# Rework of the shared-block accumulation order, the row-sum schedule and the raw-slot release in a four-layer GNN kernel

A Trainium2 kernel in raw Bass, reviewed for correctness before it was run.

## The reference

~~~python
import numpy as np
import jax
import jax.numpy as jnp
def _softmax(x, axis=-1):
    return jax.nn.softmax(x, axis=axis)
def _gelu(x):
    return jax.nn.gelu(x, approximate=True)
def _silu(x):
    return jax.nn.silu(x)
def _sigmoid(x):
    return jax.nn.sigmoid(x)
def _layernorm(x, axis=-1, eps=1e-05):
    m = jnp.mean(x, axis=axis, keepdims=True)
    v = jnp.var(x, axis=axis, keepdims=True)
    return (x - m) / jnp.sqrt(v + eps)
def _scatter_add(tgt, idx, src, axis=0):
    return tgt.at[idx].add(src)
def _segment_sum(src, seg, n):
    return jax.ops.segment_sum(src, seg, n)
kernel_name = 'mk_adj_resnorm_d4_adj_r2_033fe9'
def setup_inputs(seed: int=0):
    np.random.seed(seed)
    _w = jnp.asarray
    def _rec_inputs():
        import jax
        import jax.numpy as jnp
        _gk = jax.random.key(seed)
        x = -0.000929 + 1 * jax.random.normal(jax.random.fold_in(_gk, 1), (4096, 128), jnp.float32)
        _w = (1.0 + jnp.arange(4096, dtype=jnp.float32)) ** (-0.5)
        _w = _w / _w.mean()
        _pij = jnp.clip(0.00195312 * _w[:, None] * _w[None, :], 0.0, 1.0)
        _a = jax.random.uniform(jax.random.fold_in(_gk, 2), (4096, 4096)) < _pij
        _a = jnp.logical_or(_a, jnp.eye(4096, dtype=bool))
        _af = _a.astype(jnp.float32)
        _af = _af * jax.random.uniform(jax.random.fold_in(_gk, 3), (4096, 4096), jnp.float32, 0.05, 1)
        adj = _af
        return (x, adj)
    x, adj = _rec_inputs()
    def _L0_gnn_setup():
        import jax, jax.numpy as jnp
        import numpy as np
        NEG_SLOPE = 0.01
        N_U, N_V = (4096, 4096)
        U_F, V_F = (128, 128)
        HIDS = [128, 128]
        NUM_ROUNDS = 3
        def _glorot(key, fan_in, fan_out):
            lim = np.sqrt(6.0 / (fan_in + fan_out)).astype(np.float32)
            return jax.random.uniform(key, (fan_in, fan_out), jnp.float32, -lim, lim)
        def _mlp(x, W1, b1, W2, b2, W3, b3):
            a = jax.nn.leaky_relu
            x = a(x @ W1 + b1, NEG_SLOPE)
            x = a(x @ W2 + b2, NEG_SLOPE)
            return a(x @ W3 + b3, NEG_SLOPE)
        key = jax.random.key(seed)
        ks = jax.random.split(key, 12)
        inp = {'u_node_feats': jax.random.normal(ks[0], (N_U, U_F), jnp.float32), 'v_node_feats': jax.random.normal(ks[1], (N_V, V_F), jnp.float32), 'uv_adj_mat': jax.random.uniform(ks[2], (N_V, N_U), jnp.float32), 'vu_adj_mat': jax.random.uniform(ks[3], (N_U, N_V), jnp.float32)}
        dims_uv = [U_F] + HIDS + [V_F]
        dims_vu = [V_F] + HIDS + [U_F]
        k = 4
        for tag, dims in (('uv', dims_uv), ('vu', dims_vu)):
            for i in range(3):
                inp[f'{tag}_W{i + 1}'] = _glorot(ks[k], dims[i], dims[i + 1])
                k += 1
                inp[f'{tag}_b{i + 1}'] = jnp.zeros((dims[i + 1],), jnp.float32)
        return inp
    _L0_gnn_all = _L0_gnn_setup()
    _L0_gnn_in = {k: v for k, v in _L0_gnn_all.items() if k in ('v_node_feats', 'uv_W1', 'uv_b1', 'uv_W2', 'uv_b2', 'uv_W3', 'uv_b3', 'vu_W1', 'vu_b1', 'vu_W2', 'vu_b2', 'vu_W3', 'vu_b3')}
    del _L0_gnn_all
    def _L1_gnn_setup():
        import jax, jax.numpy as jnp
        import numpy as np
        N = 4096
        IN_DIM = 128
        OUT_DIM = 128
        key = jax.random.key(seed)
        k1, k2, k3, k4 = jax.random.split(key, 4)
        X = jax.random.normal(k1, (N, IN_DIM), dtype=jnp.float32)
        A = jax.random.uniform(k2, (N, N), dtype=jnp.float32)
        limit = float(np.sqrt(6.0 / (IN_DIM + OUT_DIM)))
        W = jax.random.uniform(k3, (OUT_DIM, IN_DIM), dtype=jnp.float32, minval=-limit, maxval=limit)
        b = jnp.zeros((OUT_DIM,), dtype=jnp.float32)
        return {'X': X, 'A': A, 'W': W, 'b': b}
    _L1_gnn_all = _L1_gnn_setup()
    _L1_gnn_in = {k: v for k, v in _L1_gnn_all.items() if k in ('W', 'b')}
    del _L1_gnn_all
    def _L2_gnn_setup():
        import jax, jax.numpy as jnp
        import numpy as np
        N = 8192
        C = 128
        F = 128
        key = jax.random.key(seed)
        k1, k2, k3, k4 = jax.random.split(key, 4)
        X = jax.random.normal(k1, (N, C), dtype=jnp.float32)
        adj = jax.random.uniform(k2, (N, N), dtype=jnp.float32)
        W = jax.random.normal(k3, (C, F), dtype=jnp.float32) * 0.05
        b = jax.random.normal(k4, (F,), dtype=jnp.float32) * 0.05
        return {'X': X, 'adj': adj, 'W': W, 'b': b}
    _L2_gnn_all = _L2_gnn_setup()
    _L2_gnn_in = {k: v for k, v in _L2_gnn_all.items() if k in ('W', 'b')}
    del _L2_gnn_all
    def _L3_gnn_setup():
        import jax, jax.numpy as jnp
        import numpy as np
        N, E, D = (4096, 4096, 128)
        key = jax.random.key(seed)
        k1, k2 = jax.random.split(key)
        X = jax.random.normal(k1, (N, D), dtype=jnp.float32)
        H = jax.random.uniform(k2, (N, E), dtype=jnp.float32)
        return {'X': X, 'H': H}
    _L3_gnn_all = _L3_gnn_setup()
    _L3_gnn_in = {k: v for k, v in _L3_gnn_all.items() if k in ()}
    del _L3_gnn_all
    return {'x': x, 'adj': adj, 'L0_gnn_v_node_feats': _L0_gnn_in['v_node_feats'], 'L0_gnn_uv_W1': _L0_gnn_in['uv_W1'], 'L0_gnn_uv_b1': _L0_gnn_in['uv_b1'], 'L0_gnn_uv_W2': _L0_gnn_in['uv_W2'], 'L0_gnn_uv_b2': _L0_gnn_in['uv_b2'], 'L0_gnn_uv_W3': _L0_gnn_in['uv_W3'], 'L0_gnn_uv_b3': _L0_gnn_in['uv_b3'], 'L0_gnn_vu_W1': _L0_gnn_in['vu_W1'], 'L0_gnn_vu_b1': _L0_gnn_in['vu_b1'], 'L0_gnn_vu_W2': _L0_gnn_in['vu_W2'], 'L0_gnn_vu_b2': _L0_gnn_in['vu_b2'], 'L0_gnn_vu_W3': _L0_gnn_in['vu_W3'], 'L0_gnn_vu_b3': _L0_gnn_in['vu_b3'], 'L1_gnn_W': _L1_gnn_in['W'], 'L1_gnn_b': _L1_gnn_in['b'], 'L2_gnn_W': _L2_gnn_in['W'], 'L2_gnn_b': _L2_gnn_in['b']}
def reference(x, adj, L0_gnn_v_node_feats, L0_gnn_uv_W1, L0_gnn_uv_b1, L0_gnn_uv_W2, L0_gnn_uv_b2, L0_gnn_uv_W3, L0_gnn_uv_b3, L0_gnn_vu_W1, L0_gnn_vu_b1, L0_gnn_vu_W2, L0_gnn_vu_b2, L0_gnn_vu_W3, L0_gnn_vu_b3, L1_gnn_W, L1_gnn_b, L2_gnn_W, L2_gnn_b):
    import jax
    import jax.numpy as jnp
    def _L0_gnn_ref(u_node_feats, v_node_feats, uv_adj_mat, vu_adj_mat, uv_W1, uv_b1, uv_W2, uv_b2, uv_W3, uv_b3, vu_W1, vu_b1, vu_W2, vu_b2, vu_W3, vu_b3):
        import jax, jax.numpy as jnp
        import numpy as np
        NEG_SLOPE = 0.01
        N_U, N_V = (4096, 4096)
        U_F, V_F = (128, 128)
        HIDS = [128, 128]
        NUM_ROUNDS = 3
        def _glorot(key, fan_in, fan_out):
            lim = np.sqrt(6.0 / (fan_in + fan_out)).astype(np.float32)
            return jax.random.uniform(key, (fan_in, fan_out), jnp.float32, -lim, lim)
        def _mlp(x, W1, b1, W2, b2, W3, b3):
            a = jax.nn.leaky_relu
            x = a(x @ W1 + b1, NEG_SLOPE)
            x = a(x @ W2 + b2, NEG_SLOPE)
            return a(x @ W3 + b3, NEG_SLOPE)
        u, v = (u_node_feats, v_node_feats)
        for _ in range(NUM_ROUNDS):
            v = _mlp(uv_adj_mat @ u, uv_W1, uv_b1, uv_W2, uv_b2, uv_W3, uv_b3)
            u = _mlp(vu_adj_mat @ v, vu_W1, vu_b1, vu_W2, vu_b2, vu_W3, vu_b3)
        return v
    def _L1_gnn_ref(X, A, W, b):
        import jax, jax.numpy as jnp
        import numpy as np
        N = 4096
        IN_DIM = 128
        OUT_DIM = 128
        A_hat = A + jnp.eye(A.shape[0], dtype=A.dtype)
        degree = A_hat.sum(axis=1)
        d_inv_sqrt = degree ** (-0.5)
        d_inv_sqrt = jnp.where(jnp.isinf(d_inv_sqrt), 0.0, d_inv_sqrt)
        A_norm = d_inv_sqrt[:, None] * A_hat * d_inv_sqrt[None, :]
        h = A_norm @ X
        return h @ W.T + b
    def _L2_gnn_ref(X, adj, W, b):
        import jax, jax.numpy as jnp
        import numpy as np
        N = 8192
        C = 128
        F = 128
        adj_hat = adj + jnp.eye(adj.shape[0], dtype=adj.dtype)
        d_inv_sqrt = 1.0 / jnp.sqrt(jnp.sum(adj_hat, axis=1))
        adj_norm = adj_hat * d_inv_sqrt[:, None] * d_inv_sqrt[None, :]
        out = adj_norm @ (X @ W) + b
        return jax.nn.relu(out)
    def _L3_gnn_ref(X, H):
        import jax, jax.numpy as jnp
        import numpy as np
        N, E, D = (4096, 4096, 128)
        msg = jnp.matmul(H.T, X)
        inv_deg = 1.0 / H.sum(axis=0)
        inv_deg = jnp.where(jnp.isinf(inv_deg), 0.0, inv_deg)
        return msg * inv_deg[:, None]
    x = _layernorm(x + _L0_gnn_ref(x, L0_gnn_v_node_feats, adj, adj, L0_gnn_uv_W1, L0_gnn_uv_b1, L0_gnn_uv_W2, L0_gnn_uv_b2, L0_gnn_uv_W3, L0_gnn_uv_b3, L0_gnn_vu_W1, L0_gnn_vu_b1, L0_gnn_vu_W2, L0_gnn_vu_b2, L0_gnn_vu_W3, L0_gnn_vu_b3), axis=-1)
    x = _layernorm(x + _L1_gnn_ref(x, adj, L1_gnn_W, L1_gnn_b), axis=-1)
    x = _layernorm(x + _L2_gnn_ref(x, adj, L2_gnn_W, L2_gnn_b), axis=-1)
    x = _layernorm(x + _L3_gnn_ref(x, adj), axis=-1)
    return x
_drawn_inputs = setup_inputs
def setup_inputs(seed=0):
    import zlib
    import numpy as np
    out = dict(_drawn_inputs(seed))
    spreads = {'L0_gnn_uv_b1': (0.0, 0.287),
     'L0_gnn_uv_b2': (0.0, 0.1),
     'L0_gnn_uv_b3': (0.0, 0.1),
     'L0_gnn_vu_b1': (0.0, 0.58),
     'L0_gnn_vu_b2': (0.0, 0.447),
     'L0_gnn_vu_b3': (0.0, 0.322),
     'L1_gnn_b': (0.0, 0.1)}
    factors = {}
    for name, (base, spread) in spreads.items():
        noise = np.random.default_rng([zlib.crc32(name.encode()), seed]).standard_normal(out[name].shape)
        drawn = base * np.exp(spread * noise) if base else spread * noise
        out[name] = jnp.asarray(drawn.astype(out[name].dtype))
    for name, factor in factors.items():
        out[name] = (out[name] * factor).astype(out[name].dtype)
    return out
~~~

## The kernel before

This version passed the check below.

Parts that the change does not touch are left out, as marked.

~~~python
from contextlib import ExitStack
from collections import namedtuple
import concourse.bass as bass
from concourse import mybir
NODES, FEATURES = 4096, 128
P = 128
BLOCK = 512
BLOCKS = NODES // BLOCK
HALF = BLOCKS // 2
TILES = BLOCK // P
NODE_TILES = NODES // P
GRANULE_TILES = 2
GRANULE = GRANULE_TILES * BLOCK
GRANULES_PER_BLOCK = TILES // GRANULE_TILES
RAW_SLOTS = 4
SPLIT_SLOTS = 4
LEAD = 3
ADJ_T = NODES // (TILES * BLOCK)
ADJ = ADJ_T + BLOCKS * BLOCKS
ROWS, LO_ROW = 64, 32
LN_EPS = 1e-5
LEAK = 0.01
MLP_U, MLP_LAST, CONV_1, CONV_2, HYPER = range(5)
KINDS = [MLP_U, MLP_U, MLP_U, MLP_U, MLP_LAST, CONV_1, CONV_2, HYPER]
FIRST_NORMED = BLOCKS * KINDS.index(MLP_LAST)
FIRST_SCALED = BLOCKS * KINDS.index(CONV_1)
DEGREE_TURN = FIRST_NORMED
Group = namedtuple("Group", "sweep second first_out step own shared counted adds_partial")
GROUPS = [
    Group(0, 0, 0, +1, (0, 1, 2, 3, 4, 5, 6, 7), (), (), False),
    Group(0, 1, 4, +1, (4, 5, 6, 7), (0, 1, 2, 3), (2, 3, 6, 7), False),
    Group(1, 0, 7, -1, (4, 5, 6, 7), (), (), True),
    Group(1, 1, 3, -1, (0, 1, 2, 3), (7, 6, 5, 4), (2, 3, 4, 5), False),
    Group(2, 0, 0, +1, (3, 2, 1, 0), (), (), True),
    Group(2, 1, 4, +1, (5, 4, 6, 7), (1, 0, 2, 3), (2, 3, 4, 5), False),
    Group(3, 0, 7, -1, (4, 5, 6, 7), (), (), True),
    Group(3, 1, 3, -1, (1, 0, 2, 3), (6, 7, 5, 4), (2, 3, 6, 7), False),
    Group(4, 0, 0, +1, (3, 2, 1, 0), (), (), True),
    Group(4, 1, 4, +1, (4, 5, 6, 7), (0, 1, 2, 3), (), False),
    Group(5, 0, 7, -1, (4, 5, 6, 7), (), (), True),
    Group(5, 1, 3, -1, (0, 1, 2, 3), (7, 6, 5, 4), (), False),
    Group(6, 0, 0, +1, (3, 2, 1, 0), (), (), True),
    Group(6, 1, 4, +1, (0, 1, 2, 3, 4, 5, 6, 7), (), (), False),
    Group(7, 0, 7, -1, (0, 1, 2, 3, 4, 5, 6, 7), (), (), False),
    Group(7, 1, 3, -1, (0, 1, 2, 3, 4, 5, 6, 7), (), (), False),
]
def blocks_of(group):
    if not group.shared:
        return group.own
    return tuple(b for pair in zip(group.own, group.shared) for b in pair)
def granules_of(group):
    return GRANULES_PER_BLOCK * len(blocks_of(group))
def before(group, count):
    return sum(HALF * count(g) for g in GROUPS[:GROUPS.index(group)])
Turn = namedtuple("Turn", "group i n out tails fresh last granules granule0 block0")
Tail = namedtuple("Tail", "kind n out sweep stage")
ALL, FIRST, SECOND = range(3)
LONG_TAILS = (MLP_LAST,)
def turn_of(group, i, last=False):
    sweep, per_turn = group.sweep, granules_of(group)
    fresh = isinstance(i, int) and i == 0 and not group.second
    first_of_group = isinstance(i, int) and i == 0
    n = BLOCKS * sweep + HALF * group.second + i
    out = group.first_out + group.step * i
    tails = []
    if fresh:
        if sweep:
            tails.append(Tail(KINDS[sweep - 1], n - 1, out, sweep - 1, ALL))
    else:
        kind = KINDS[sweep]
        split = kind in LONG_TAILS
        second_turn = isinstance(i, int) and i == 1 and not group.second
        if split and not second_turn and (not group.second or first_of_group):
            tails.append(Tail(kind, n - 2, out - 2 * group.step, sweep, SECOND))
        tails.append(Tail(kind, n - 1, out - group.step, sweep, FIRST if split and not group.second else ALL))
    return Turn(group, i, n, out, tails, fresh, last, per_turn,
                before(group, granules_of) + i * per_turn,
                before(group, lambda g: len(blocks_of(g))) + i * len(blocks_of(group)))
# ... lines 79 to 110 left out
OWN, FRESH_OWN = 5, 10
def steps_at(turn, places, order, k):
    return [(tail, step) for tail in turn.tails for step in order if places(turn, tail).get(step) == k]
VECTOR_STEPS = {MLP_U: 0, MLP_LAST: 12, CONV_1: 15, CONV_2: 16, HYPER: 15}
# ... lines 115 to 117 left out
def gnn_stack(nc, stream, weights, mlp_biases, last_biases, conv_biases, constants, out):
    f32, f32r = mybir.dt.float32, mybir.dt.float32r
    ALU, ACT, AX = mybir.AluOpType, mybir.ActivationFunctionType, mybir.AxisListType
    ds = bass.ds
    ctx = ExitStack()
    with ctx:
        def sb(name, shape, dt=f32):
            return ctx.enter_context(nc.sbuf_tensor(name, shape, dt))
        def bank_pair(name):
            return ctx.enter_context(nc.psum_tensor(name, [P, 2 * BLOCK], f32))
        def bank(name):
            return ctx.enter_context(nc.psum_tensor(name, [P, BLOCK], f32))
        def sem(name):
            return ctx.enter_context(nc.semaphore(name))
# ... lines 132 to 182 left out
        ident_r = sb("ident_r", [P, 2 * P], f32r)
        ones = sb("ones", [P, 1])
        pool_scratch = sb("pool_scratch", [P, 1])
        acc = bank_pair("acc")
        part = bank_pair("part")
        dense = [bank("dense0"), bank("dense1")]
        natural = bank("natural")
        degree_sums = bank("degree_sums")
        raw_loaded = [sem(f"raw_loaded{k}") for k in range(RAW_SLOTS)]
        x_loaded = [sem(f"x_loaded{k}") for k in range(BLOCKS)]
        constants_loaded = sem("constants_loaded")
        constants_hi = sem("constants_hi")
        constants_ready = sem("constants_ready")
        ones_set = sem("ones_set")
        hi_done = sem("hi_done")
        lo_done = sem("lo_done")
        granule_used = sem("granule_used")
        row_added = sem("row_added")
        evacuated = sem("evacuated")
        part_free = sem("part_free")
        dense_done = [sem(f"dense_done{k}") for k in range(2)]
        pre_ready = [sem(f"pre_ready{k}") for k in range(3)]
        act_ready = [sem(f"act_ready{k}") for k in range(3)]
        natural_done = sem("natural_done")
        u_hi_ready = sem("u_hi_ready")
        u_ready = sem("u_ready")
        own_ready = sem("own_ready")
        scale_out_ready = sem("scale_out_ready")
        scale_in_ready = sem("scale_in_ready")
        x_bias_ready = sem("x_bias_ready")
        var_ready = sem("var_ready")
        root_ready = sem("root_ready")
        rstd_ready = sem("rstd_ready")
        normed = sem("normed")
        saved = sem("saved")
        vector_step = sem("vector_step")
        degree_step = sem("degree_step")
        x_hi_ready = sem("x_hi_ready")
        x_split = sem("x_split")
        degree_summed = sem("degree_summed")
        degree_safe_ready = sem("degree_safe_ready")
        degree_root_ready = sem("degree_root_ready")
        degrees_ready = sem("degrees_ready")
        out_stored = sem("out_stored")
        def cols(block):
            return ds(block * BLOCK, BLOCK)
        def tile(t):
            return slice(t * P, (t + 1) * P)
        def bank_of(pair, n):
            return pair[:, ds((n & 1) * BLOCK, BLOCK)]
        def part_turn(turn):
            return before(turn.group, lambda g: 1 if g.shared else 0) + turn.i
        def partial_cols(turn):
            low = HALF if max(turn.group.first_out, turn.group.first_out + turn.group.step) >= HALF else 0
            return cols(turn.out - low)
        def has_own(turn):
            return KINDS[turn.group.sweep] in (CONV_1, CONV_2)
        def is_counted(turn, k):
            return k < turn.granules and k // GRANULES_PER_BLOCK in turn.group.counted
        CONSTANTS = 16 * (4 + TILES + 1)
        block = ctx.enter_context(nc.Block())
        @block.sync
        def _(sp):
            def load_x(c):
                sp.dma_start(x_res[:, c * BLOCK:(c + 1) * BLOCK],
                             stream[c // TILES, :, (c % TILES) * BLOCK:(c % TILES + 1) * BLOCK])\
                  .then_inc(x_loaded[c], 16)
            def turn_loads(turn):
                first = ADJ if turn.group.sweep == len(KINDS) - 1 else ADJ_T
                for place, jb in enumerate(blocks_of(turn.group)):
                    if isinstance(turn.n, int) and turn.n == 0:
                        load_x(place)
                    number = turn.block0 + place
                    slot = place % RAW_SLOTS
                    if not (isinstance(number, int) and number < RAW_SLOTS):
                        sp.wait_ge(lo_done, GRANULES_PER_BLOCK * (number - RAW_SLOTS + 1))
                    sp.dma_start(raw[:, slot, :],
                                 stream[ds(turn.out * BLOCKS + (first + jb), 1), :, :].rearrange("o p n -> (o p) n"))\
                      .then_inc(raw_loaded[slot], 16)
            run_turns(sp, turn_loads)
        @block.gpsimd
        def _(pool):
            nc.gpsimd.memset(ones[:], 1.0).then_inc(ones_set, 1)
            pool.wait_ge(ones_set, 1)
            nc.gpsimd.memset(row_sums[:], 0.0).then_inc(row_added, 1)
            nc.gpsimd.memset(normed_n[:, 0:1], 0.0).then_inc(saved, 1)
            for sweep in range(KINDS.index(MLP_LAST), len(KINDS)):
                group = GROUPS[2 * sweep]
                with pool.Fori(0, BLOCKS) as i:
                    tail = BLOCKS * sweep - FIRST_NORMED + i
                    out_block = group.first_out + group.step * i
                    if KINDS[sweep] == CONV_1:
                        pool.wait_ge(normed, tail)
                        pool.wait_ge(saved, tail + 1)
# ... lines 277 to 282 left out
                    if KINDS[sweep] != HYPER:
                        nc.gpsimd.tensor_copy(x_res[:, cols(out_block)], normed_n[:]).then_inc(saved, 1)
                    else:
                        pool.dma_start(out[ds(out_block, 1), :, :].rearrange("o p n -> (o p) n"),
                                       normed_n[:]).then_inc(out_stored, 16)
# ... lines 288 to 291 left out
        def _(act):
            def granule(turn, k):
                number = turn.granule0 + k
                block_place = k // GRANULES_PER_BLOCK
                slot = block_place % RAW_SLOTS
                if k % GRANULES_PER_BLOCK == 0:
                    act.wait_ge(raw_loaded[slot], 16 * (turn_block_round(turn) + block_place // RAW_SLOTS + 1))
                if not (isinstance(number, int) and number < SPLIT_SLOTS):
                    act.wait_ge(granule_used, number - SPLIT_SLOTS + 1)
                start = (k % GRANULES_PER_BLOCK) * GRANULE
                if not is_counted(turn, k):
# ... lines 303 to 305 left out
                for t in range(GRANULE_TILES):
                    jt = blocks_of(turn.group)[block_place] * TILES + (k % GRANULES_PER_BLOCK) * GRANULE_TILES + t
                    done = nc.scalar.activation(
                        mat_hi[:, k % SPLIT_SLOTS, t * BLOCK:(t + 1) * BLOCK],
                        raw[:, slot, start + t * BLOCK:start + (t + 1) * BLOCK], ACT.Copy,
                        accum_out=col_sums[:, jt, ds(turn.out, 1)])
                done.then_inc(hi_done, 1)
            def turn_block_round(turn):
                g = turn.group
                return before(g, lambda q: len(blocks_of(q))) // RAW_SLOTS + turn.i * (len(blocks_of(g)) // RAW_SLOTS)
            def tail_step(tail, step):
                e, kind = tail.n, tail.kind
                norm_tail = e - FIRST_NORMED
                if step in ("leaky1", "leaky2"):
                    k = int(step[-1]) - 1
                    bias = (tail.sweep % 2) * 2 + k
                    act.wait_ge(dense_done[k], e + 1)
                    nc.scalar.activation(pre_t[:], dense[k % 2][:], ACT.Identity,
                                         bias=b_mlp[:, bias:bias + 1]).then_inc(pre_ready[k], 1)
                elif step == "leaky3":
                    act.wait_ge(natural_done, e + 1)
                    nc.scalar.activation(pre_t[:], natural[:], ACT.Copy).then_inc(pre_ready[2], 1)
                elif step == "scale_out":
                    act.wait_ge(normed, norm_tail)
                    table = {CONV_1: conv1_scale, CONV_2: conv2_scale, HYPER: hyper_scale}[kind]
                    nc.scalar.activation(scale_out[:], table[:, ds(tail.out * TILES, TILES)],
                                         ACT.Copy).then_inc(scale_out_ready, 1)
                elif step == "scale_in":
                    if kind == MLP_LAST:
                        act.wait_ge(degrees_ready, 1)
                    table = {MLP_LAST: conv1_scale, CONV_1: conv2_scale}[kind]
                    act.wait_ge(u_ready, e + 1)
                    nc.scalar.activation(scale_in[:], table[:, ds(tail.out * TILES, TILES)],
                                         ACT.Copy).then_inc(scale_in_ready, 1)
                elif step == "root":
                    act.wait_ge(var_ready, norm_tail + 1)
                    nc.scalar.activation(root[:], var_eps[:], ACT.Sqrt).then_inc(root_ready, 1)
                elif step == "operand":
                    target = u_hi[(tail.sweep + 1) % 2]
                    if kind == MLP_U:
                        act.wait_ge(act_ready[2], e + 1)
                        source = act_n[:]
                    else:
                        act.wait_ge(normed, norm_tail + 1)
                        source = normed_n[:]
                    if kind in (MLP_U, CONV_2):
                        nc.scalar.activation(target[:, cols(tail.out)], source, ACT.Copy).then_inc(u_hi_ready, 1)
                        return
                    act.wait_ge(scale_in_ready, norm_tail + 1)
                    for c in range(TILES):
                        done = nc.scalar.activation(target[:, ds(tail.out * BLOCK + c * P, P)], normed_n[:, tile(c)],
                                                    ACT.Copy, scale=scale_in[:, c:c + 1])
                    done.then_inc(u_hi_ready, 1)
            def load_constants():
                act.dma_start(b_mlp[:], mlp_biases).then_inc(constants_loaded, 16)
                act.dma_start(w[:], weights).then_inc(constants_loaded, 16)
                act.dma_start(ident[:], constants).then_inc(constants_loaded, 16)
                act.dma_start(partial[0:ROWS, 0:2 * BLOCK], last_biases.partition_broadcast(ROWS))\
                   .then_inc(constants_loaded, 16)
                for k in range(TILES + 1):
                    act.dma_start(b_conv[:, k, :], conv_biases[k // TILES, :].partition_broadcast(P))\
                       .then_inc(constants_loaded, 16)
            def split_turn(turn):
                order = ("scale_out", "scale_in", "leaky1", "leaky2", "leaky3", "root", "operand")
                for k in range(LEAD, turn.granules + LEAD + 1):
                    for tail, step in steps_at(turn, split_places, order, k):
                        tail_step(tail, step)
                    if has_own(turn) and k == (FRESH_OWN if turn.fresh else OWN):
                        act.wait_ge(granule_used, turn.granule0)
                        if turn.fresh:
                            act.wait_ge(u_ready, turn.n + 1)
                        here = turn.group.sweep % 2
                        nc.scalar.activation(own_hi[:], u_hi[here][:, cols(turn.out)].bitcast(f32), ACT.Copy)
                        nc.scalar.activation(own_lo[:], u_lo[here][:, cols(turn.out)].bitcast(f32),
                                             ACT.Copy).then_inc(own_ready, 1)
                    if isinstance(turn.n, int) and turn.n == 0 and k < turn.granules and k % GRANULES_PER_BLOCK == 0:
                        split_x(k // GRANULES_PER_BLOCK)
                    if isinstance(turn.n, int) and turn.n == 0 and k == turn.granules:
                        act.wait_ge(constants_loaded, CONSTANTS)
                        nc.scalar.activation(ident_r[:], ident[:], ACT.Copy)
                        nc.scalar.activation(b_last[:], partial[0:ROWS, 0:2 * BLOCK],
                                             ACT.Copy).then_inc(constants_hi, 1)
                    if k < turn.granules + (0 if turn.last else LEAD):
                        granule(turn, k)
                if not turn.group.adds_partial:
                    act.wait_ge(granule_used, turn.granule0 + turn.granules)
                    nc.scalar.activation(out_t[:], bank_of(acc, turn.n), ACT.Copy).then_inc(evacuated, 1)
                if turn.group.shared:
                    act.wait_ge(granule_used, turn.granule0 + turn.granules)
                    nc.scalar.activation(partial[:, partial_cols(turn)], bank_of(part, turn.n),
                                         ACT.Copy).then_inc(part_free, 1)
                if isinstance(turn.n, int) and turn.n == DEGREE_TURN:
                    act.wait_ge(degree_safe_ready, 1)
                    nc.scalar.activation(degree_root[:], degree_safe[:], ACT.Sqrt).then_inc(degree_root_ready, 1)
            first = turn_of(GROUPS[0], 0)
            def split_x(c):
                act.wait_ge(x_loaded[c], 16)
                done = nc.scalar.activation(u_hi[0][:, c * BLOCK:(c + 1) * BLOCK],
                                            x_res[:, c * BLOCK:(c + 1) * BLOCK], ACT.Copy)
                done.then_inc(x_hi_ready, 1)
            for k in range(LEAD):
                if k % GRANULES_PER_BLOCK == 0:
                    split_x(k // GRANULES_PER_BLOCK)
                granule(first, k)
            load_constants()
            nc.scalar.activation(root[:], x_res[:, 0:TILES], ACT.Copy).then_inc(part_free, 2)
            run_turns(act, split_turn)
            finale, = turn_of(GROUPS[-1], HALF).tails
            for step in ("scale_out", "root"):
                tail_step(finale, step)
        @block.vector
        def _(dve):
            def granule(turn, k):
                number = turn.granule0 + k
                slot = (k // GRANULES_PER_BLOCK) % RAW_SLOTS
                start = (k % GRANULES_PER_BLOCK) * GRANULE
                dve.wait_ge(hi_done, number + 1)
                if is_counted(turn, k):
                    g = turn.group
                    adds_before = (before(g, lambda q: len(q.counted) * TILES)
                                   + turn.i * len(g.counted) * TILES
                                   + sorted(g.counted).index(k // GRANULES_PER_BLOCK) * TILES
                                   + (k % GRANULES_PER_BLOCK) * GRANULE_TILES)
                    for t in range(GRANULE_TILES):
                        dve.wait_ge(row_added, adds_before + t + 1)
                        nc.vector.tensor_tensor(row_sums[:, cols(turn.out)], row_sums[:, cols(turn.out)],
                                                raw[:, slot, start + t * BLOCK:start + (t + 1) * BLOCK],
                                                ALU.add).then_inc(row_added, 1)
                nc.vector.tensor_tensor(mat_lo[:, k % SPLIT_SLOTS, :], raw[:, slot, start:start + GRANULE],
                                        mat_hi[:, k % SPLIT_SLOTS, :].bitcast(f32),
                                        ALU.subtract).then_inc(lo_done, 1)
            def tail_step(tail, step, count):
                e, kind, where = tail.n, tail.kind, tail.out
                norm_tail = e - FIRST_NORMED
                there = (tail.sweep + 1) % 2
                def signalled(instruction):
                    count[0] += 1
                    instruction.then_inc(vector_step, 1)
                def wait_own():
                    dve.wait_ge(vector_step, vector_steps_before(tail) + count[0])
                if step in ("leaky1", "leaky2"):
                    k = int(step[-1]) - 1
                    dve.wait_ge(pre_ready[k], e + 1)
                    nc.vector.scalar_tensor_tensor(act_t[:], pre_t[:], LEAK, pre_t[:], ALU.mult,
                                                   ALU.max).then_inc(act_ready[k], 1)
                elif step == "leaky3":
                    dve.wait_ge(pre_ready[2], e + 1)
                    nc.vector.scalar_tensor_tensor(act_n[:], pre_t[:], LEAK, pre_t[:], ALU.mult,
                                                   ALU.max).then_inc(act_ready[2], 1)
                elif step == "moments":
                    x_here = x_res[:, cols(where)]
                    if kind != MLP_LAST:
                        dve.wait_ge(natural_done, e + 1)
                        dve.wait_ge(saved, norm_tail + 1)
                    if kind == MLP_LAST:
                        dve.wait_ge(act_ready[2], e + 1)
                        signalled(nc.vector.tensor_tensor(sum_n[:], act_n[:], x_here, ALU.add))
                    elif kind in (CONV_1, CONV_2):
                        dve.wait_ge(scale_out_ready, e - FIRST_SCALED + 1)
                        if kind == CONV_1:
                            dve.wait_ge(x_bias_ready, e - FIRST_SCALED + 1)
                        for c in range(TILES):
                            signalled(nc.vector.scalar_tensor_tensor(
                                sum_n[:, tile(c)], natural[:, tile(c)], scale_out[:, c:c + 1],
                                x_bias[:, tile(c)] if kind == CONV_1 else b_conv[:, TILES, :],
                                ALU.mult, ALU.add))
                        if kind == CONV_2:
# ... lines 473 to 491 left out
                elif step == "norm":
# ... lines 493 to 505 left out
                    for c in range(TILES):
                        done = nc.vector.tensor_scalar(normed_n[:, tile(c)], sum_n[:, tile(c)],
                                                       moments[:, c, 0:1], rstd[:, c:c + 1],
                                                       ALU.subtract, ALU.mult)
                    done.then_inc(normed, 1)
                    assert count[0] == VECTOR_STEPS[kind], (kind, count[0])
                elif step == "operand":
                    dve.wait_ge(u_hi_ready, e + 1)
                    high, low = u_hi[there], u_lo[there]
                    if kind in (MLP_U, CONV_2):
                        source = act_n if kind == MLP_U else normed_n
                        nc.vector.tensor_tensor(low[:, cols(where)], source[:], high[:, cols(where)].bitcast(f32),
                                                ALU.subtract).then_inc(u_ready, 1)
                        return
                    dve.wait_ge(scale_in_ready, norm_tail + 1)
                    for c in range(TILES):
                        here = ds(where * BLOCK + c * P, P)
                        done = nc.vector.scalar_tensor_tensor(low[:, here], normed_n[:, tile(c)], scale_in[:, c:c + 1],
                                                              high[:, here].bitcast(f32), ALU.mult, ALU.subtract)
                    done.then_inc(u_ready, 1)
            def degrees():
                steps = [0]
# ... lines 528 to 554 left out
            def split_turn(turn):
                order = ("leaky1", "leaky2", "leaky3", "moments", "norm", "operand")
                counts = {tail.stage: [0] for tail in turn.tails}
                for k in range(LEAD, turn.granules + LEAD + 1):
# ... lines 559 to 562 left out
                    if isinstance(turn.n, int) and turn.n == 0 and k == turn.granules:
                        dve.wait_ge(constants_hi, 1)
                        nc.vector.tensor_tensor(b_last[LO_ROW:ROWS, :], partial[LO_ROW:ROWS, 0:2 * BLOCK],
                                                b_last[LO_ROW:ROWS, :].bitcast(f32),
                                                ALU.subtract).then_inc(constants_ready, 1)
                    if k < turn.granules + (0 if turn.last else LEAD):
                        granule(turn, k)
                if turn.group.adds_partial:
                    dve.wait_ge(granule_used, turn.granule0 + turn.granules)
                    nc.vector.tensor_tensor(out_t[:], bank_of(acc, turn.n), partial[:, partial_cols(turn)],
                                            ALU.add).then_inc(evacuated, 1)
# ... lines 574 to 576 left out
            def split_x(c):
                dve.wait_ge(x_hi_ready, c + 1)
                here = slice(c * BLOCK, (c + 1) * BLOCK)
                nc.vector.tensor_tensor(u_lo[0][:, here], x_res[:, here], u_hi[0][:, here].bitcast(f32),
                                        ALU.subtract).then_inc(x_split, 1)
                if c == BLOCKS - 1:
                    dve.wait_ge(x_split, BLOCKS)
                    nc.vector.memset(inv_root[:], 0.0).then_inc(u_ready, 1)
            for k in range(LEAD):
                if k % GRANULES_PER_BLOCK == 0:
# ... lines 587 to 595 left out
        def _(pe):
            def tail_step(tail, step):
                e, kind = tail.n, tail.kind
                norm_tail = e - FIRST_NORMED
                if step in ("dense1", "dense2"):
                    k = int(step[-1]) - 1
                    if k == 0:
                        pe.wait_ge(evacuated, e + 2)
                    else:
                        pe.wait_ge(act_ready[k - 1], e + 1)
                    nc.tensor.matmul(dense[k][:], w[:, (tail.sweep % 2) * 3 + k, :], (act_t if k else out_t)[:],
                                     start=True, stop=True).then_inc(dense_done[k], 1)
                elif step == "natural":
                    if kind == MLP_U:
                        pe.wait_ge(u_ready, e + 1)
                    elif kind == MLP_LAST:
                        pe.wait_ge(act_ready[2], e)
                    else:
                        pe.wait_ge(normed, norm_tail)
                    if kind in (MLP_U, MLP_LAST):
                        mlp = tail.sweep % 2
                        nc.tensor.matmul(natural[:], ident_r[0:ROWS, P:2 * P], b_last[:, mlp * BLOCK:(mlp + 1) * BLOCK],
                                         start=True, stop=False)
                        pe.wait_ge(act_ready[1], e + 1)
                        for c in range(TILES):
                            done = nc.tensor.matmul(natural[:, tile(c)], act_t[:, tile(c)], w[:, mlp * 3 + 2, :],
                                                    start=False, stop=c == TILES - 1)
                        done.then_inc(natural_done, 1)
                        return
                    pe.wait_ge(evacuated, e + 2)
                    for c in range(TILES):
                        if kind == HYPER:
                            done = nc.tensor.transpose(natural[:, tile(c)], out_t[:, tile(c)], ident[:, 0:P])
                        else:
                            done = nc.tensor.matmul(natural[:, tile(c)], out_t[:, tile(c)],
                                                    w[:, 6 if kind == CONV_1 else 7, :], start=True, stop=True)
                    done.then_inc(natural_done, 1)
            def sum_degrees():
                counted = sum(HALF * TILES * len(g.counted) for g in GROUPS)
                assert counted == BLOCKS * NODE_TILES
                pe.wait_ge(row_added, counted + 1)
                pe.wait_ge(ones_set, 1)
                for t in range(NODE_TILES):
                    done = nc.tensor.matmul(degree_sums[:, t:t + 1], row_sums[:, tile(t)], ones[:],
                                            start=True, stop=True)
                done.then_inc(degree_summed, 1)
            def products(turn):
                group, n = turn.group, turn.n
                here, there = group.sweep % 2, (group.sweep + 1) % 2
                if not (isinstance(n, int) and n == 0):
                    pe.wait_ge(evacuated, n)
                    if turn.fresh:
                        pe.wait_ge(u_ready, n)
                if group.shared:
                    pe.wait_ge(part_free, part_turn(turn) + 1)
                acc_out, part_out = bank_of(acc, n), bank_of(part, n)
                last_place = len(blocks_of(group)) - 1
                for k in range(turn.granules):
                    place = k // GRANULES_PER_BLOCK
                    jb, shared = blocks_of(group)[place], bool(group.shared) and place % 2 == 1
                    if k % GRANULES_PER_BLOCK == 0:
                        if isinstance(n, int) and n == 0:
                            pe.wait_ge(x_split, place + 1)
                        elif place == last_place and (turn.fresh or group.shared):
                            pe.wait_ge(u_ready, n + 1)
                    pe.wait_ge(lo_done, turn.granule0 + k + 1)
                    for target, parity in ((acc_out, here), (part_out, there))[:1 + shared]:
                        first_place = 1 if target is part_out else 0
                        for t in range(GRANULE_TILES):
                            jt = jb * TILES + (k % GRANULES_PER_BLOCK) * GRANULE_TILES + t
                            start = place == first_place and k % GRANULES_PER_BLOCK == 0 and t == 0
                            stop = (k == turn.granules - 1 and t == GRANULE_TILES - 1
                                    and not (has_own(turn) and target is acc_out))
                            strip = slice(t * BLOCK, (t + 1) * BLOCK)
                            hi, lo = mat_hi[:, k % SPLIT_SLOTS, strip], mat_lo[:, k % SPLIT_SLOTS, strip]
                            nc.tensor.matmul(target, u_hi[parity][:, tile(jt)], hi, start=start, stop=False)
                            nc.tensor.matmul(target, u_hi[parity][:, tile(jt)], lo, start=False, stop=False)
                            done = nc.tensor.matmul(target, u_lo[parity][:, tile(jt)], hi,
                                                    start=False, stop=stop)
                    if has_own(turn) and k == turn.granules - 1:
                        pe.wait_ge(own_ready, n - FIRST_SCALED + 1)
                        for operand in (own_hi, own_lo):
                            for t in range(TILES):
                                done = nc.tensor.matmul(acc[:, ds((n & 1) * BLOCK + t * P, P)], operand[:, tile(t)],
                                                        ident_r[:, 0:P], start=False,
                                                        stop=operand is own_lo and t == TILES - 1)
                    done.then_inc(granule_used, 1)
                    if isinstance(n, int) and n == 0 and k == turn.granules - 1:
                        pe.wait_ge(constants_ready, 1)
                    order = ("dense1", "dense2", "natural")
                    for tail, step in steps_at(turn, tensor_places, order, k):
                        tail_step(tail, step)
                    if k == LEAD and isinstance(n, int) and n == DEGREE_TURN:
                        sum_degrees()
            run_turns(pe, products)
            tail_step(turn_of(GROUPS[-1], HALF).tails[0], "natural")
def kernel(x, adj, L0_gnn_v_node_feats, L0_gnn_uv_W1, L0_gnn_uv_b1, L0_gnn_uv_W2, L0_gnn_uv_b2,
           L0_gnn_uv_W3, L0_gnn_uv_b3, L0_gnn_vu_W1, L0_gnn_vu_b1, L0_gnn_vu_W2, L0_gnn_vu_b2,
           L0_gnn_vu_W3, L0_gnn_vu_b3, L1_gnn_W, L1_gnn_b, L2_gnn_W, L2_gnn_b):
    import numpy as np
    import concourse.bacc as bacc
    from concourse.bass_utils import run_bass_kernel_spmd
    a, x = np.asarray(adj), np.asarray(x)
    strip = (-1, P, TILES * BLOCK)
    two_rows = np.zeros((P, P), np.float32)
    two_rows[[0, LO_ROW]] = 1
    arrays = {
        "stream": np.concatenate([
            x.reshape(ADJ_T, -1, P, FEATURES).transpose(0, 2, 1, 3).reshape(strip),
            a.reshape(BLOCKS, BLOCK, BLOCKS, TILES, P).transpose(0, 2, 4, 3, 1).reshape(strip),
            a.reshape(BLOCKS, TILES, P, BLOCKS, BLOCK).transpose(3, 0, 2, 1, 4).reshape(strip)]),
        "weights": np.stack([np.asarray(m) for m in (
            L0_gnn_uv_W1, L0_gnn_uv_W2, L0_gnn_uv_W3, L0_gnn_vu_W1, L0_gnn_vu_W2, L0_gnn_vu_W3,
# ... lines 709 to 711 left out
        "last_biases": np.concatenate([np.tile(np.asarray(b), TILES) for b in (L0_gnn_uv_b3, L0_gnn_vu_b3)]),
# ... lines 713 to 715 left out
    arrays = {name: np.ascontiguousarray(value) for name, value in arrays.items()}
    nc = bacc.Bacc("TRN2", target_bir_lowering=False, num_devices=1)
    args = [nc.dram_tensor(name, v.shape, mybir.dt.from_np(v.dtype), kind="ExternalInput").ap()
            for name, v in arrays.items()]
    out = nc.dram_tensor("out_blocks", (BLOCKS, P, BLOCK), mybir.dt.float32, kind="ExternalOutput").ap()
# ... lines 721 to 724 left out
~~~

## The change

The change shortens the critical path around the turns that use one adjacency block for both the current sweep and the next one. The tensor engine finishes the current sweep's accumulator first and signals it through a new semaphore, `acc_done`. It then waits for the newest operand block and adds the last place's products into the partial accumulator. The vector engine emits the low half of each granule before doing its row-sum additions, so the loader waits one granule longer while counting is active. The counted places and the shared block order are redistributed to match.

~~~diff
--- before.py
+++ after.py
@@ -27,15 +27,15 @@
 DEGREE_TURN = FIRST_NORMED
 Group = namedtuple("Group", "sweep second first_out step own shared counted adds_partial")
 GROUPS = [
     Group(0, 0, 0, +1, (0, 1, 2, 3, 4, 5, 6, 7), (), (), False),
-    Group(0, 1, 4, +1, (4, 5, 6, 7), (0, 1, 2, 3), (2, 3, 6, 7), False),
+    Group(0, 1, 4, +1, (4, 5, 6, 7), (0, 1, 2, 3), (2, 4, 5, 7), False),
     Group(1, 0, 7, -1, (4, 5, 6, 7), (), (), True),
-    Group(1, 1, 3, -1, (0, 1, 2, 3), (7, 6, 5, 4), (2, 3, 4, 5), False),
+    Group(1, 1, 3, -1, (0, 1, 2, 3), (7, 6, 5, 4), (2, 4, 5, 7), False),
     Group(2, 0, 0, +1, (3, 2, 1, 0), (), (), True),
-    Group(2, 1, 4, +1, (5, 4, 6, 7), (1, 0, 2, 3), (2, 3, 4, 5), False),
+    Group(2, 1, 4, +1, (5, 4, 6, 7), (2, 0, 1, 3), (2, 3, 5, 6), False),
     Group(3, 0, 7, -1, (4, 5, 6, 7), (), (), True),
-    Group(3, 1, 3, -1, (1, 0, 2, 3), (6, 7, 5, 4), (2, 3, 6, 7), False),
+    Group(3, 1, 3, -1, (1, 0, 2, 3), (5, 6, 7, 4), (2, 3, 5, 6), False),
     Group(4, 0, 0, +1, (3, 2, 1, 0), (), (), True),
     Group(4, 1, 4, +1, (4, 5, 6, 7), (0, 1, 2, 3), (), False),
     Group(5, 0, 7, -1, (4, 5, 6, 7), (), (), True),
     Group(5, 1, 3, -1, (0, 1, 2, 3), (7, 6, 5, 4), (), False),
@@ -197,8 +197,9 @@
         hi_done = sem("hi_done")
         lo_done = sem("lo_done")
         granule_used = sem("granule_used")
         row_added = sem("row_added")
+        acc_done = sem("acc_done")
         evacuated = sem("evacuated")
         part_free = sem("part_free")
         dense_done = [sem(f"dense_done{k}") for k in range(2)]
         pre_ready = [sem(f"pre_ready{k}") for k in range(3)]
@@ -236,8 +237,11 @@
             low = HALF if max(turn.group.first_out, turn.group.first_out + turn.group.step) >= HALF else 0
             return cols(turn.out - low)
         def has_own(turn):
             return KINDS[turn.group.sweep] in (CONV_1, CONV_2)
+        def counting(group):
+            counted = [k for k, g in enumerate(GROUPS) if g.counted]
+            return int(counted[0] <= GROUPS.index(group) <= counted[-1] + 1)
         def is_counted(turn, k):
             return k < turn.granules and k // GRANULES_PER_BLOCK in turn.group.counted
         CONSTANTS = 16 * (4 + TILES + 1)
         block = ctx.enter_context(nc.Block())
@@ -254,9 +258,9 @@
                         load_x(place)
                     number = turn.block0 + place
                     slot = place % RAW_SLOTS
                     if not (isinstance(number, int) and number < RAW_SLOTS):
-                        sp.wait_ge(lo_done, GRANULES_PER_BLOCK * (number - RAW_SLOTS + 1))
+                        sp.wait_ge(lo_done, GRANULES_PER_BLOCK * (number - RAW_SLOTS + 1) + counting(turn.group))
                     sp.dma_start(raw[:, slot, :],
                                  stream[ds(turn.out * BLOCKS + (first + jb), 1), :, :].rearrange("o p n -> (o p) n"))\
                       .then_inc(raw_loaded[slot], 16)
             run_turns(sp, turn_loads)
@@ -387,9 +391,12 @@
                                              ACT.Copy).then_inc(constants_hi, 1)
                     if k < turn.granules + (0 if turn.last else LEAD):
                         granule(turn, k)
                 if not turn.group.adds_partial:
-                    act.wait_ge(granule_used, turn.granule0 + turn.granules)
+                    if turn.group.shared:
+                        act.wait_ge(acc_done, part_turn(turn) + 1)
+                    else:
+                        act.wait_ge(granule_used, turn.granule0 + turn.granules)
                     nc.scalar.activation(out_t[:], bank_of(acc, turn.n), ACT.Copy).then_inc(evacuated, 1)
                 if turn.group.shared:
                     act.wait_ge(granule_used, turn.granule0 + turn.granules)
                     nc.scalar.activation(partial[:, partial_cols(turn)], bank_of(part, turn.n),
@@ -419,8 +426,11 @@
                 number = turn.granule0 + k
                 slot = (k // GRANULES_PER_BLOCK) % RAW_SLOTS
                 start = (k % GRANULES_PER_BLOCK) * GRANULE
                 dve.wait_ge(hi_done, number + 1)
+                nc.vector.tensor_tensor(mat_lo[:, k % SPLIT_SLOTS, :], raw[:, slot, start:start + GRANULE],
+                                        mat_hi[:, k % SPLIT_SLOTS, :].bitcast(f32),
+                                        ALU.subtract).then_inc(lo_done, 1)
                 if is_counted(turn, k):
                     g = turn.group
                     adds_before = (before(g, lambda q: len(q.counted) * TILES)
                                    + turn.i * len(g.counted) * TILES
@@ -430,11 +440,8 @@
                         dve.wait_ge(row_added, adds_before + t + 1)
                         nc.vector.tensor_tensor(row_sums[:, cols(turn.out)], row_sums[:, cols(turn.out)],
                                                 raw[:, slot, start + t * BLOCK:start + (t + 1) * BLOCK],
                                                 ALU.add).then_inc(row_added, 1)
-                nc.vector.tensor_tensor(mat_lo[:, k % SPLIT_SLOTS, :], raw[:, slot, start:start + GRANULE],
-                                        mat_hi[:, k % SPLIT_SLOTS, :].bitcast(f32),
-                                        ALU.subtract).then_inc(lo_done, 1)
             def tail_step(tail, step, count):
                 e, kind, where = tail.n, tail.kind, tail.out
                 norm_tail = e - FIRST_NORMED
                 there = (tail.sweep + 1) % 2
@@ -649,38 +656,50 @@
                 if group.shared:
                     pe.wait_ge(part_free, part_turn(turn) + 1)
                 acc_out, part_out = bank_of(acc, n), bank_of(part, n)
                 last_place = len(blocks_of(group)) - 1
-                for k in range(turn.granules):
+                def granule_products(k, for_part):
                     place = k // GRANULES_PER_BLOCK
-                    jb, shared = blocks_of(group)[place], bool(group.shared) and place % 2 == 1
-                    if k % GRANULES_PER_BLOCK == 0:
-                        if isinstance(n, int) and n == 0:
-                            pe.wait_ge(x_split, place + 1)
-                        elif place == last_place and (turn.fresh or group.shared):
-                            pe.wait_ge(u_ready, n + 1)
-                    pe.wait_ge(lo_done, turn.granule0 + k + 1)
-                    for target, parity in ((acc_out, here), (part_out, there))[:1 + shared]:
-                        first_place = 1 if target is part_out else 0
-                        for t in range(GRANULE_TILES):
-                            jt = jb * TILES + (k % GRANULES_PER_BLOCK) * GRANULE_TILES + t
-                            start = place == first_place and k % GRANULES_PER_BLOCK == 0 and t == 0
-                            stop = (k == turn.granules - 1 and t == GRANULE_TILES - 1
-                                    and not (has_own(turn) and target is acc_out))
-                            strip = slice(t * BLOCK, (t + 1) * BLOCK)
-                            hi, lo = mat_hi[:, k % SPLIT_SLOTS, strip], mat_lo[:, k % SPLIT_SLOTS, strip]
-                            nc.tensor.matmul(target, u_hi[parity][:, tile(jt)], hi, start=start, stop=False)
-                            nc.tensor.matmul(target, u_hi[parity][:, tile(jt)], lo, start=False, stop=False)
-                            done = nc.tensor.matmul(target, u_lo[parity][:, tile(jt)], hi,
-                                                    start=False, stop=stop)
-                    if has_own(turn) and k == turn.granules - 1:
+                    first_place, parity, target = (1, there, part_out) if for_part else (0, here, acc_out)
+                    last = k == turn.granules - 1
+                    for t in range(GRANULE_TILES):
+                        jt = (blocks_of(group)[place] * TILES
+                              + (k % GRANULES_PER_BLOCK) * GRANULE_TILES + t)
+                        start = place == first_place and k % GRANULES_PER_BLOCK == 0 and t == 0
+                        stop = last and t == GRANULE_TILES - 1 and (for_part or not has_own(turn))
+                        strip = slice(t * BLOCK, (t + 1) * BLOCK)
+                        hi, lo = mat_hi[:, k % SPLIT_SLOTS, strip], mat_lo[:, k % SPLIT_SLOTS, strip]
+                        nc.tensor.matmul(target, u_hi[parity][:, tile(jt)], hi, start=start, stop=False)
+                        nc.tensor.matmul(target, u_hi[parity][:, tile(jt)], lo, start=False, stop=False)
+                        done = nc.tensor.matmul(target, u_lo[parity][:, tile(jt)], hi, start=False, stop=stop)
+                    if last and not for_part and has_own(turn):
                         pe.wait_ge(own_ready, n - FIRST_SCALED + 1)
                         for operand in (own_hi, own_lo):
                             for t in range(TILES):
                                 done = nc.tensor.matmul(acc[:, ds((n & 1) * BLOCK + t * P, P)], operand[:, tile(t)],
                                                         ident_r[:, 0:P], start=False,
                                                         stop=operand is own_lo and t == TILES - 1)
-                    done.then_inc(granule_used, 1)
+                    return done
+                for k in range(turn.granules):
+                    place = k // GRANULES_PER_BLOCK
+                    shared = bool(group.shared) and place % 2 == 1
+                    if k % GRANULES_PER_BLOCK == 0:
+                        if isinstance(n, int) and n == 0:
+                            pe.wait_ge(x_split, place + 1)
+                        elif place == last_place and turn.fresh:
+                            pe.wait_ge(u_ready, n + 1)
+                    pe.wait_ge(lo_done, turn.granule0 + k + 1)
+                    done = granule_products(k, False)
+                    if shared and place == last_place:
+                        if k == turn.granules - 1:
+                            done.then_inc(acc_done, 1)
+                            pe.wait_ge(u_ready, n + 1)
+                            for waiting in range(turn.granules - GRANULES_PER_BLOCK, turn.granules):
+                                granule_products(waiting, True).then_inc(granule_used, 1)
+                    else:
+                        if shared:
+                            done = granule_products(k, True)
+                        done.then_inc(granule_used, 1)
                     if isinstance(n, int) and n == 0 and k == turn.granules - 1:
                         pe.wait_ge(constants_ready, 1)
                     order = ("dense1", "dense2", "natural")
                     for tail, step in steps_at(turn, tensor_places, order, k):
~~~

## The check

The check is the build for the chip, then a run in the instruction-level simulator with its race detector on. The run must end, and the outputs must be finite and agree with the reference within bounds. The ways it can end:

A. it passes
B. a data race: two accesses to the same memory (SBUF, PSUM or DRAM) that nothing orders, a PSUM bank conflict among them
C. a semaphore race: a wait that different increments can meet, or an increment or clear that is not ordered with a wait and can change what the wait sees
D. deadlock or hang: instructions wait on each other for ever, whether the build finds the cycle, the simulator stops, or the run times out
E. NaN or inf turns up in an output or on the way
F. wrong values: finite, but they differ from the reference by more than the check allows
G. a read of memory that was never written or still holds another tile's data, or an access out of bounds
H. the build refuses the kernel: no space, an operand or instruction that the hardware rules do not allow, or a check of the builder such as low-precision accumulation
I. the chip stops the program with an error

## The review, before the run

**Row-sum coverage.** Each (out, block) pair must be counted exactly once.
- Outs 4..7: group 1 visits (4,0,5,1,6,2,7,3), and places (2,4,5,7) give 5,6,2,3. Group 5 now visits (5,2,4,0,6,1,7,3), and places (2,3,5,6) give 4,0,1,7. The union is 0..7.
- Outs 3..0: group 3 gives 1,2,5,4. Group 7 visits (1,5,0,6,2,7,3,4) and gives 0,6,7,3. The union is again 0..7.
- All counted places are at least 2. This matters because `is_counted` rejects the three granules split ahead in the previous turn.
- The total is still 64 blocks, so `row_added` still reaches 257.

**Raw slots.** `lo_done` now fires before the additions that read `raw`. The loader adds `counting(turn.group)`, which is 1 for groups 1 to 8. Block B therefore waits until granule 2(B-3) is subtracted, and that follows every addition on block B-4 in vector program order. Group 8 is included, so it covers group 7's last blocks. The old code relied on the same in-order release. No cycle appears, because granule 2(B-3) never needs block B.

**`granule_used`.** In a shared turn, granules 0..13 increment once each. Granules 14 and 15 increment in the deferred loop, for 16 in all. Granule 18 on the scalar engine needs 15, so slot 2 is not rewritten before granule 14's partial products finish.

**Deadlock at the moved `u_ready` wait.** The tensor engine now blocks at k=15 instead of k=14. Granules 16 and 17 need only granules 12 and 13 used. Granule 18 needs granule 14, as before. The operand step must precede granule 18 in both versions, so nothing new can block.

**`acc_done`.** There is one increment per shared turn, and the wait is `part_turn(turn) + 1`. In the conv turn the increment sits on the last own matmul. The scalar engine reads `acc` while the tensor engine writes `part`, and these are different banks. The Trainium skill's PSUM page makes bank and quadrant the collision unit. `out_t` is safe: its readers for the previous tail come before k=15 in tensor order. Turn n+2 still waits on `evacuated` before reusing the bank.

**Accumulation flags.** `start` falls at place 0 for `acc` and place 1 for `part`. `stop` for `part` falls in the deferred granule 15. The two groups keep separate banks.

**Other `u` reads.** Accumulator products at the last place no longer wait on `u_ready`. They read the current parity, which the fresh turn's wait completed.

**Least trusted place: block 2 at place 1 of group 5, and block 5 at place 1 of group 7.**
- In turn 20, k=2, `part` reads operand block 2, written by tail 18 during turn 19. Previously this block sat at place 5. No explicit `u_ready` wait covers it now.
- One ordering is `lo_done` for granule 2, split at k=10 of turn 19. It covers the operand step if that step is at k=10 or earlier. Fresh short turns force this: at k=11 their last-place wait would deadlock. Ordinary short turns probably use the same places.
- A second ordering is `dense1` in turn 20. It waits for turn 19's evacuation, which the vector engine does after its whole loop, including tail 18's operand. If `dense1` is at k=0 or 1, k=2 is ordered.
- A race needs both a k=11 operand and a `dense1` at k=2 or later. The place tables are in omitted lines, so this stays the main residual risk. Later turns of these groups are covered by the end-of-turn `u_ready` wait.

**Numerics and shapes.** Only the summation order of row sums, of partials and, in groups 5 and 7, of the `acc` products changes. No buffer shape or dtype changes. One semaphore is added, far below the limit.

Chances: A 83%, B 8%, C 1%, D 4%, E 0.5%, F 2%, G 0.5%, H 0.5%, I 0.5%.
Forecast: A.

## The result

The version passed the check.

## Which parts matter

Each of these was run through the same check:

- the change without its part at lines 258 to 258 (from `sp.wait_ge(lo_done, GRANULES_PER_BLOCK * (number - RAW_SLOTS + 1))`) of the kernel before: failed with a data race ("RaceCondition: Single-core race (core 0) / WRITE(raw) without proper synchronization with prior op READ(raw) which is DVE instruction #97, but this WRITE is only synchronized with DVE instructions through #96. The current op is SDMA packets on HWDGE queue of SP (qSPDynamicHW) engines 0,1,2,3,4,5,6,7,8,9,10,11,12,13,14,15 (#46 on engine 0). / Prior Instruction I-4751 : DVE TensorTensor wait:S[row_added]>=R[DVE_tmp_4748] out=[dt.float32@row_sums_set:R[DVE_tmp_4736][[4096, 128], [1, 512]]] in=[dt.float32@row_sums_set:R[DVE_tmp_4736][[4096, 128], [1, 512]], ")
- the change without its part at lines 391 to 423 (from `act.wait_ge(granule_used, turn.granule0 + turn.granules)`) of the kernel before: deadlocked ("DeadlockException: Deadlock detected! / simulate(): machine quiescent with 32 timeline(s) still parked — deadlock: /   core 0 I-11293: parked on SemWait { wait: SyncWait { sync_type: semaphore, id: 141, ant_name: Some("normed"), wait_mode: sem_ge_reg, wait_value: None, wait_reg: Some("Pool_tmp_1737") }, receive_overhead_ns: 8 }")
- the change without its part at lines 653 to 682 (from `for k in range(turn.granules):`) of the kernel before: deadlocked ("DeadlockException: Deadlock detected! / simulate(): machine quiescent with 10 timeline(s) still parked — deadlock: /   core 0 I-11451: parked on SemWait { wait: SyncWait { sync_type: semaphore, id: 117, ant_name: Some("lo_done"), wait_mode: sem_ge_reg, wait_value: None, wait_reg: Some("SP_tmp_254") }, receive_overhead_ns: 0 }")

## Why

The riskiest part is the release of `raw`. The vector engine now subtracts first and adds row sums afterwards, and both read the same `raw` slot. The loader of block B used to wait for `GRANULES_PER_BLOCK * (number - RAW_SLOTS + 1)` on `lo_done`, which is 2(B-3). That value is reached by the subtract of the last granule of block B-4, and two additions on that granule now follow it.

The new `+ counting(turn.group)` asks for one more increment. It comes from the first subtract of block B-3, which stands after those additions in vector program order. The run without this term shows the slip: WRITE(raw) against a row-sum `TensorTensor` that is "DVE instruction #97", while the write is "only synchronized with DVE instructions through #96".

The range of `counting` also matters. The counted groups are 1, 3, 5 and 7, so it holds for groups 1 to 8. Group 8 must be inside: place 6 of group 7's last turn is counted, and place 2 of group 8's first turn reuses its slot. Stopping at group 7 would reopen the same race by the code; that is not run.

The extra increment closes no cycle. It comes from block B-3, which is loaded before block B, and the changed kernel ran to its end.

The new semaphore balances. Each shared turn makes one `done.then_inc(acc_done, 1)`, and the scalar engine waits for `part_turn(turn) + 1`. Without the tensor-engine part, nothing increments `acc_done`. The scalar engine reaches its first such wait after the granule loop of turn 4, the first shared turn, and stays there. This is a missing increment and not a circle of waits. Everything behind it starves, down to the loader's `lo_done` wait that the message names.

The run without lines 391 to 423 is weaker evidence. That range holds the scalar engine's new wait and also the place where the subtract is inserted. The deletion of the old subtract stands later, in another hunk. If the deletion stayed, no granule subtract is left and `lo_done` never rises, which alone explains the deadlock. Read by the code, the old `granule_used` wait would only delay the evacuation: the deferred products need `u_ready` at n+1, which comes from tail n-1 and not from turn n's evacuation. So this run does not prove that `acc_done` is needed for progress. The wait change alone is not run.

The deferred products are safe for slots. Granules 14 and 15 raise `granule_used` only in the deferred loop, after their `part` matmuls, for 16 increments in a shared turn. Raising it after the `acc` products would have let granule 18 overwrite slot 2 too early; that is not run. Granule 18's split needs granule 14, so the tail's operand step must precede it, as it did when the wait stood at k=14.

The counted places still cover each pair once. For outs 4 to 7, group 1 counts blocks 5, 6, 2, 3 and group 5 counts 4, 0, 1, 7. For outs 3 to 0, group 3 counts 1, 2, 5, 4 and group 7 counts 0, 6, 7, 3. Every counted place is at least 2, past the three granules split in the preceding turn. A pair counted twice in place of another would still satisfy the total of 64 blocks and would give wrong row sums; that is not run.

Operand block 2 at place 1 of group 5, and block 5 at place 1 of group 7, were written only one turn before the group's first turn. The clean run with the race detector says they are ordered. Which wait does it, `lo_done` or the `evacuated` wait of `dense1`, depends on place tables in omitted lines, so the evidence does not settle it.

## On a chip

The release of `raw` rests on additions being finished when a later subtract signals; the Trainium skill's TensorE page calls the vector queue strict FIFO, and no chip run is shown. Evacuating `acc` while `part` is being written needs them in different banks, since the skill's PSUM page says the hardware raises an error and does not stall on a collision; the code declares two separate bank pairs.

## The review in hindsight

The review was right, and the deciding step was the one on raw slots. It saw that `lo_done` "now fires before the additions that read `raw`" and that the added increment follows every addition on block B-4 in vector program order. It also checked that group 8 is inside the range. The run without that term failed with exactly the race this argument describes.

The `acc_done` count was also sound, and the run without the tensor-engine part fits it.

Its main doubt, block 2 in turn 20, was a fair place to distrust and did not fail. "No explicit `u_ready` wait covers it now" does not speak of the `natural` step of an `MLP_U` tail, `pe.wait_ge(u_ready, e + 1)`, whose place is in omitted lines. For tail 19 in turn 20 the count of that wait takes in tail 18's operand, but a wait orders only the reads behind it, and this is no gap in the argument: `natural` needs results that follow from `dense1`, so it cannot come ahead of the `dense1` wait that the review names. Since the places are in omitted lines, the doubt could not have been closed fully either way.

## What to carry to other kernels

When a signalling instruction is moved ahead of other readers of the same buffer, recount what the signal proves: the waiter must ask for an increment that comes after the last reader has finished. Extend that stronger wait past the last group with such readers, because the next group's loads reuse their slots. When a wait moves to a new semaphore, check that the increment and the wait are changed together, since a wait with no increment starves every engine behind it.
